# A change to a kernel

A Trainium2 kernel in raw Bass. Each change is traced through the code before it is run; then its result is given, and at the end why.

## The inputs

From the reference program:

~~~python
kernel_name = 'mk_adaln_d1_jaxref_r4_60af2d'
~~~

The reference program's inputs, by name, type and shape:

~~~text
L0_attn_x: float32 [4, 2048, 256]
L0_attn_Wq: float32 [256, 256]
L0_attn_Wk: float32 [256, 256]
L0_attn_Wv: float32 [256, 256]
L0_attn_Wo: float32 [256, 256]
L0_attn_bo: float32 [256]
L0_attn_proj: float32 [16, 64, 16]
L0_ffn_router_prob: float32 [4, 512, 4]
L0_ffn_norm_w: float32 [256]
L0_ffn_norm_b: float32 [256]
L0_ffn_q_w: float32 [256, 256]
L0_ffn_q_b: float32 [256]
L0_ffn_k_w: float32 [256, 256]
L0_ffn_k_b: float32 [256]
L0_ffn_v_w: float32 [256, 256]
L0_ffn_v_b: float32 [256]
L0_ffn_o_w: float32 [256, 256]
L0_ffn_o_b: float32 [256]
L0_c: float32 [4, 256]
L0_wmod: float32 [256, 1536]
~~~

## The kernel

This version passes the check below. Parts that the changes do not touch are left out, as marked.

~~~python
from contextlib import ExitStack
import concourse.bass as bass
from concourse import mybir
F32 = mybir.dt.float32
F32R = mybir.dt.float32r
ALU = mybir.AluOpType
ACT = mybir.ActivationFunctionType
AX = mybir.AxisListType
P = 128
CH = 512
TPC = CH // P
PARTS = ((0, 0), (0, 1), (1, 0))
# ... lines 13 to 30 left out
def adaln_block(nc, x, Wq, Wk, Wv, Wo, bo, proj, norm_w, norm_b, q_w, q_b, k_w, k_b, v_w, v_b, o_w, o_b,
                cond, wmod, out):
    B, T, D = x.shape
    NH, NM, DK = proj.shape
    H2N, EXPERTS = 8, 4
    DH = D // H2N
    KD = D // P
    NT, NC = T // P, T // CH
    GR = NH * NM // P
    assert NC == EXPERTS and NT == NC * TPC and KD == 2 and GR == 8
    PHI = 1.0 / NM ** 0.5
    QS = 1.0 / DK ** 0.5
    SCALE = float(D) ** -0.5
# ... lines 44 to 52 left out
    NU = len(units)
    KT = T // P
    STEPS = KT // 2
    MAXU = TPC * NC
    SLOTS = len(stages) * STEPS
    QS6, KS6, PSUMS = 6, 6, 4
# ... lines 59 to 64 stand in the diff
    stream += [(u, i, kc) for u in range(1, NU) for i in range(TPC) for kc in range(NC)]
    last_of = {u: p for p, (u, _, _) in enumerate(stream)}
# ... lines 67 to 69 left out
    k_scr = nc.dram_tensor("k_scr", (2, D, T), F32, kind="Internal").ap()
    q_scr = nc.dram_tensor("q_scr", (2, D, T), F32, kind="Internal").ap()
    one_scr = nc.dram_tensor("one_scr", (KS6, T), F32, kind="Internal").ap()
    with ExitStack() as ctx:
        def sb(name, shape, dt=F32, stack=ctx):
            return stack.enter_context(nc.sbuf_tensor(name, shape, dt))
        def sem(name):
            return ctx.enter_context(nc.semaphore(name))
        X = sb("X", [P, NT, D])
# ... lines 79 to 81 left out
        WoG, BOG = sb("WoG", [P, KD, D]), sb("BOG", [P, D])
        W2T = sb("W2T", [P, KD, 3 * D])
        OWT = sb("OWT", [P, KD, D])
        OWG = sb("OWG", [P, KD, D])
        PB = sb("PB", [P, 2, 2, CH], F32R)
        MODB = sb("MODB", [P, B, 4, D])
        MODC = sb("MODC", [P, 2, KD, B])
        BO, VB, OB = sb("BO", [P, D]), sb("VB", [P, D]), sb("OB", [P, D])
        COLS = sb("COLS", [P, 4, KD])
        COLM = sb("COLM", [P, 2, 2])
        QBS = sb("QBS", [P, KD])
        ident = sb("ident", [P, P])
# ... lines 94 to 108 left out
        GS = sb("GS", [P, 2, 2, D], stack=s0)
        s0.close()
        s1 = ExitStack()
        QOP = sb("QOP", [97, QS6, CH], F32R, stack=s1)
        KOP = sb("KOP", [97, KS6, T], F32R, stack=s1)
# ... lines 114 to 122 left out
        N2 = sb("N2", [P, 2, 2 * NH], stack=s2)
        QKT = sb("QKT", [P, 2, 4, P], F32R, stack=s2)
        MXK, MXQ = sb("MXK", [P, NH], stack=s2), sb("MXQ", [P, NH], stack=s2)
# ... lines 126 to 137 left out
        PR = sb("PR", [P, 2, 2, 2, CH], stack=s5)
        TS0 = sb("TS0", [P, 2, 2, CH], stack=s5)
# ... lines 140 to 146 stand in the diff
        MXN = sb("MXN", [P, 2, 32])
        MXT = sb("MXT", [P, 2, 32])
        s3 = ExitStack()
        NUM = sb("NUM", [P, NC + 1, CH], stack=s3)
        s3.close()
        DENS = sb("DENS", [P, CH])
        KVS = DENS[:].rearrange("p (a j n) -> p a j n", a=2, j=2)
        NUMS = sb("NUMS", [P, 2, CH])
        R = sb("R", [P, TPC, 2, 4, 2])
        RB = sb("RB", [P, TPC, 2, P])
        MT = sb("MT", [P, 2, CH])
        XSQ = sb("XSQ", [P, 2, NH * NM])
        PS = ctx.enter_context(nc.psum_tensor("PS", [P, 8, CH], F32))
        def bank(i, n=1):
            return PS[:, i:i + n, :].rearrange("p b n -> p (b n)")
        def out_ps(e):
            if e == 0:
                return bank(2, 2)
            return bank(0) if e == 1 else bank(1)[:, (0 if e == 2 else 4 * width[2]):][:, 0:TPC * width[e]]
        names = """w_in c_in vec_in pj_in id0 id_ok nb0 mh_ok mk0
                   wT wT_sb pT pT_sb sig sc_ok mod mod_sb setup_ok
# ... lines 168 to 176 stand in the diff
        shift = [S[f"shift{i}"] for i in range(QS6)]
# ... lines 178 to 184 left out
        def blocks(s):
            n0 = 3 * s + (1 if s > slot_of[0] else 0)
            return [(n0 + t, t) for t in ((0, 1, 2, 3) if expert[s] == 0 else (0, 1, 2))]
        def max_bank(p):
            return p % 3 if p >= INSIDE else 4 + p % 4
        def exps(b, p, n, w, q):
            return 2 * ((NU * b + first_of[p]) * STEPS + n * len(stages[p]) + w) + q + 1
        def score_bank(p, n, w, q):
            return 3 + (exps(0, p, n, w, q) - 1) % 3
        def sums(k):
# ... lines 195 to 202 stand in the diff
        def wait_all(eng, *waits):
            for s_, value in waits:
                eng.wait_ge(s_, value)
        @block.sync
        def _(sp):
            for w, src in enumerate((Wq, Wk, Wv, Wo, q_w, k_w, v_w, o_w)):
                sp.dma_start(WN[:, w], src.rearrange("(e p) d -> p e d", p=P)).then_inc(S["w_in"], 16)
            sp.dma_start(WM[:], wmod.rearrange("(k p) n -> p k n", p=P)).then_inc(S["c_in"], 16)
# ... lines 211 to 213 left out
            for dst, src in ((BO, bo), (VB, v_b), (OB, o_b)):
                sp.dma_start(dst[:], src.rearrange("(a n) -> a n", a=1).broadcast_to([P, D])).then_inc(S["vec_in"], 16)
# ... lines 216 to 218 left out
            sp.wait_ge(S["nb0"], 1)
# ... lines 220 to 222 left out
            sp.wait_ge(S["one_set"], 1)
            for i in range(KS6):
                sp.dma_start(one_scr[i:i + 1, :].rearrange("o (p n) -> (o p) n", n=DH), ones[0:T // DH, :]
                             ).then_inc(S["one_st"], 16)
            sp.wait_ge(S["one_st"], 16 * KS6)
# ... lines 228 to 232 left out
            def load_q(b, u):
                h, c = units[u]
                for r, half in ((0, 0), (32, 1), (64, 0)):
                    sp.dma_start(QOP[r:r + DH, u % QS6].bitcast(F32),
                                 q_scr[half, h * DH:(h + 1) * DH, c * CH:(c + 1) * CH]).then_inc(q_in[u % QS6], 16)
            def batch(b, last):
                for s in range(NC):
                    e = expert[s]
# ... lines 241 to 254 stand in the diff
                def load_k(h):
                    for r, half in ((0, 0), (32, 0), (64, 1)):
# ... lines 257 to 271 stand in the diff
                    for u in (2 * p + 1, 2 * p + 2):
                        if u < NU:
                            load_shift(u)
                    if p < len(stages) - 1:
                        wait_all(sp, (S["sc_b"], exps(b, p, STEPS - 1, len(stage) - 1, 1)))
# ... lines 277 to 282 left out
                for k, e in enumerate(results):
                    s = slot_of[e]
                    sp.wait_ge(S["fin"], NC * b + k + 1)
                    sp.dma_start(ov[:, bass.ds(b * NC + e, 1)].rearrange("p o t d -> p (o t) d"),
                                 X[:, slot(s)]).then_inc(st[s], 16)
# ... lines 288 to 298 left out
        def _(pool):
# ... lines 300 to 314 left out
            def low_h(b, t):
                n = b * NT + t
                wait_all(pool, (S["hT"], KD * (n + 1)), (S["hT_hi"], KD * (n + 1)))
                g.tensor_tensor(HTR[:, 1], HT[:], HTR[:, 0].bitcast(F32), ALU.subtract).then_inc(S["hT_lo"], 1)
            def first_norm(b, t, par, at):
                n = b * NT + t
                if at >= 2:
                    wait_all(pool, (S["xT"], n - 1))
                if at == 0 and b > 0:
                    wait_all(pool, (S["pv"], SLOTS * b))
                wait_all(pool, (S["rstd1"], n + 1))
                g.tensor_scalar(XH[:, par], X[:, t], MV1[:, par, 0:1], RSTD1[:, par:par + 1], ALU.subtract, ALU.mult
                                ).then_inc(S["xh"], 1)
            def norms(b, t, par):
                wait_all(pool, (S["sq"], b * NT + t + 1))
                sq = SQ[:].rearrange("p (h d) -> p h d", d=DK)
                for i, w in enumerate((8, 4, 2)):
                    g.tensor_tensor(sq[:, :, 0:w], sq[:, :, 0:w], sq[:, :, w:2 * w], ALU.add).then_inc(S["n2_half"], 1)
# ... lines 333 to 337 left out
            def prelude(b):
                rsqrt_tile(b, 0, 0)
                first_norm(b, 0, 0, 0)
# ... lines 341 to 346 stand in the diff
                low_h(b, 0)
                norms(b, 0, 0)
                low_h(b, 1)
            def batch(b):
                def rsqrt(cols, ready, signal, n):
                    wait_all(pool, (S[ready], n))
# ... lines 353 to 373 stand in the diff
                        s = it - 1
                        for op, m, ready, signal in ((ALU.mult, 2, "h2a", "h2m"), (ALU.add, 1, "h2m", "h2")):
                            wait_all(pool, (S[ready], (NC if ready == "h2a" else NC - 1) * b + s + 1))
                            g.tensor_tensor(Hh[:, slot(s)], Hh[:, slot(s)],
                                            MODB[:, bass.ds(b, 1), m, :].broadcast_to([P, TPC, D]), op
                                            ).then_inc(S[signal], 1)
                    if it < NC:
# ... lines 381 to 389 stand in the diff
                        own_g(g.tensor_tensor(Hh[:, slot(s), 0:m], Hh[:, slot(s), 0:m], OB[:, 0:m]
                                              .rearrange("p (o d) -> p o d", o=1).broadcast_to([P, TPC, m]), ALU.add))
                    elif step == 1:
# ... lines 393 to 400 stand in the diff
                for k in range(SLOTS):
                    stage = stages[k // STEPS]
                    pool.wait_ge(S["ex"], exps(b, k // STEPS, k % STEPS, len(stage) - 1, 1))
                    if k >= PSUMS:
                        pool.wait_ge(S["den2"], SLOTS // 2 * b + (k - PSUMS) // 2 + 1)
                    pair = PR[:, k % 2, 0:len(stage)]
                    g.tensor_tensor(sums(k)[:, 0:len(stage)], pair[:, :, 0], pair[:, :, 1], ALU.add
# ... lines 408 to 422 left out
        def _(act):
# ... lines 424 to 427 left out
            def modulated(b, t, at):
                n = b * NT + t
                waits = [(S["xT"], n + 1)]
                if at >= 1:
                    waits.append((S["qkv"], n))
                wait_all(act, *waits)
                for k in range(KD):
                    a.activation(HT[:, k], bank(5)[:, D + k * P:D + (k + 1) * P], ACT.Identity,
                                 bias=MODC[:, 0, k, bass.ds(b, 1)], scale=MODC[:, 1, k, bass.ds(b, 1)]
                                 ).then_inc(S["hT"], 1)
                    a.activation(HTR[:, 0, k], bank(5)[:, D + k * P:D + (k + 1) * P], ACT.Identity,
                                 bias=MODC[:, 0, k, bass.ds(b, 1)], scale=MODC[:, 1, k, bass.ds(b, 1)]
                                 ).then_inc(S["hT_hi"], 1)
            def project(b, t, at):
                n = b * NT + t
                act.wait_ge(S["qk"], n + 1)
                if at >= 1:
                    act.wait_ge(S["qkT"], n)
                a.activation(QK[:], bank(4), ACT.Copy).then_inc(S["qk_sb"], 1)
# ... lines 447 to 458 left out
            def values_out(b, t, par, at):
# ... lines 460 to 463 left out
                a.activation(V1[:, par], bank(5)[:, 0:D], ACT.Copy).then_inc(S["v_sb"], 1)
            def query_features(b, t, half):
                wait_all(act, (S["eqt"], 2 * (b * NT + t) + half + 1))
                a.activation(PHIQ[:, half * 4:half * 4 + 4, bass.ds(t * P, P)],
                             bank(6).rearrange("p (g n) -> p g n", g=4), ACT.Copy, bias=FAVOR_EPS * PHI,
                             scale=PHI).then_inc(S["phiq"], 1)
            def prelude(b):
# ... lines 471 to 475 left out
                modulated(b, 1, 1)
# ... lines 477 to 500 stand in the diff
                for it in range(NC + 3):
                    if it < NC:
# ... lines 503 to 506 left out
                        a.activation(DENS[:], bank(6), ACT.Copy).then_inc(S["den_sb"], 1)
                        for j in range(2):
# ... lines 509 to 511 left out
                            a.activation(NUMS[:, j], bank(4 + j), ACT.Copy).then_inc(S["num_sb"], 1)
# ... lines 513 to 515 left out
                        for i2 in range(2):
                            half = slice(2 * i2, 2 * i2 + 2)
                            src = R[:, half].rearrange("p i j q (h o) -> p (i j q h) o", o=1)
                            a.activation(RB[:, half].rearrange("p i j (g d) -> p (i j g) d", d=DK),
# ... lines 520 to 537 stand in the diff
                        for k in range(KD if e == 0 else 1):
                            weight, bias = ((COLM[:, e - 2, 0:1], COLM[:, e - 2, 1:2]) if e >= 2 else
                                            (COLS[:, 0, k:k + 1], COLS[:, 1, k:k + 1]))
                            a.activation(XNT[:, k], bank(k), ACT.Identity, bias=bias, scale=weight
                                         ).then_inc(S["xn_sb"], 1)
                def upper_rows(p):
# ... lines 544 to 547 left out
                    a.activation(CS[0:rows, 0], PS[2 * DH:2 * DH + rows, 6, :], ACT.Copy).then_inc(S["cs_up"], 1)
                    act.wait_ge(S["den2"], SLOTS // 2 * b + STEPS // 2 * (p + 1))
# ... lines 550 to 555 stand in the diff
                        act.wait_ge(S["pv"], SLOTS * b + k - 1)
                        act.wait_ge(S["psum_t"], SLOTS * b + k - 1)
                    for w in range(len(stages[p])):
                        for q in range(2):
                            act.wait_ge(S["sc_b"], exps(b, p, n, w, q))
                            a.activation(PR[:, k % 2, w, q], bank(score_bank(p, n, w, q)), ACT.Exp
# ... lines 562 to 577 left out
        def _(dve):
# ... lines 579 to 583 left out
            own(v.tensor_tensor(SC[:], SC[:], CT[:], ALU.mult))
            for k in range(KD):
# ... lines 586 to 592 stand in the diff
                    src = bank(w).rearrange("p (k n) -> p k n", k=KD)
                    for k in range(KD):
# ... lines 595 to 606 left out
                v.tensor_scalar(dst[:, :, o * D:(o + 1) * D], bank(w).rearrange("p (k n) -> p k n", k=KD), s, None,
                                ALU.mult).then_inc(S["wT_sb"], 1)
# ... lines 609 to 622 left out
            for b in range(B):
# ... lines 624 to 626 left out
                gate, t0, t1 = MODB[:, b, 0:4:3], GS[:, 0], GS[:, 1]
# ... lines 628 to 653 left out
            def stats_of(b, t, par):
                if t >= 2:
                    dve.wait_ge(S["xh"], b * NT + t - 1)
                return mark(v.bn_stats(STAT1[:, par], X[:, t]))
# ... lines 658 to 666 left out
            def low_qk(b, t):
                n = b * NT + t
                dve.wait_ge(S["qkT_sb"], n + 1)
                v.tensor_tensor(QKT[:, 1].rearrange("p a n -> p (a n)"), bank(4),
                                QKT[:, 0].bitcast(F32).rearrange("p a n -> p (a n)"), ALU.subtract
                                ).then_inc(S["qkT_lo"], 1)
            def heads(ap):
                return ap.rearrange("p (h m) -> p h m", m=NM)
            def largest(src, mx, ready, n):
                dve.wait_ge(ready, n + 1)
                return mark(v.tensor_reduce(mx[:], heads(src), AX.X, ALU.max))
            def with_norm(mx, n2, n, counted):
                dve.wait_ge(S["n2"], n + 1)
                dve.wait_ge(S["dve_own"], counted)
                return mark(v.scalar_tensor_tensor(mx[:], n2, 0.5, mx[:], ALU.mult, ALU.add))
            def shifted(src, mx, dst, counted, signal):
                dve.wait_ge(S["dve_own"], counted)
                v.tensor_tensor(heads(dst), heads(src),
                                mx[:].rearrange("p (h o) -> p h o", o=1).broadcast_to([P, NH, NM]),
                                ALU.subtract).then_inc(signal, 1)
            def batch(b):
                def tile(t, par, at):
                    n = b * NT + t
                    more = at < NT - 3
# ... lines 691 to 710 stand in the diff
                over_tiles(tile)
# ... lines 712 to 723 left out
                def maxima(p0, p1):
                    for p in range(p0, min(p1, NU * MAXU)):
                        u, i, kc = stream[p]
                        dve.wait_ge(S["am"], NU * MAXU * b + p + 1)
                        v.tensor_reduce(MXP[:, u % 2, i, kc:kc + 1], bank(max_bank(p)), AX.X, ALU.max
# ... lines 729 to 738 stand in the diff
                    if it < NC:
# ... lines 740 to 747 left out
                    if 1 <= it <= NC:
                        dve.wait_ge(S["rstd2"], g)
# ... lines 750 to 754 left out
                        v_ins.then_inc(S["h2a"], 1)
                    if it < NC:
                        if it > 0:
                            dve.wait_ge(S["yps"], 2 * g)
                        for i2 in range(2):
                            half = slice(i2 * 2 * P, (i2 + 1) * 2 * P)
                            dve.wait_ge(S["rT"], 2 * g + i2 + 1)
# ... lines 762 to 764 left out
                    if 2 <= it < NC + 2:
                        dve.wait_ge(S["rstd3"], g - 1)
                        if it > 2:
                            dve.wait_ge(S["x2T"], g - 2)
                        for i in range(TPC):
                            t = (it - 2) * TPC + i
                            m = D if expert[it - 2] == 0 else P
                            centred(X2[:, i, 0:m], Hh[:, t, 0:m], t).then_inc(S["x2"], 1)
# ... lines 773 to 780 stand in the diff
                            t = expert[it - 3] * TPC + 2 * i2
                            v.tensor_tensor(V2[:, t:t + 2], bank(i2).rearrange("p (t d) -> p t d", t=2),
                                            VB[:].rearrange("p (o d) -> p o d", o=1).broadcast_to([P, 2, D]), ALU.add
                                            ).then_inc(S["v2_sb"], 1)
                    if it == NC:
                        dve.wait_ge(S["h2a"], g)
# ... lines 787 to 791 left out
                    if it < NC:
                        if it == 0:
                            dve.wait_ge(S["xb"], NT * (b + 1))
                        for i2 in range(2):
                            dve.wait_ge(S["yps"], 2 * g + i2 + 1)
                            half = slice(it * TPC + 2 * i2, it * TPC + 2 * i2 + 2)
# ... lines 798 to 831 left out
            def result(b, k):
                e = results[k]
                s, m = slot_of[e], width[e]
                src = out_ps(e).rearrange("p (t d) -> p t d", t=TPC)
# ... lines 836 to 869 left out
        def _(pe):
            mm, tr = nc.tensor.matmul, nc.tensor.transpose
# ... lines 872 to 904 left out
            def x_transposes(b, t, par, at):
                n = b * NT + t
                pe.wait_ge(S["xh"], n + 1)
# ... lines 908 to 912 left out
            def project(b, t, at):
                n = b * NT + t
                pe.wait_ge(S["hT_lo"], n + 1)
                if at >= 1:
                    pe.wait_ge(S["qkT_lo"], n)
                for m, (x_, w_) in enumerate(PARTS):
                    for k in range(KD):
# ... lines 920 to 925 stand in the diff
                last.then_inc(S["qkv"], 1)
            def qk_transposes(b, t, at):
                n = b * NT + t
                pe.wait_ge(S["qk_sb"], n + 1)
                for q in range(4):
                    last = tr(bank(4)[:, q * P:(q + 1) * P], QK[:, q * P:(q + 1) * P], ident[:])
                last.then_inc(S["qkT"], 1)
            def query_features(b, t, half, at):
                n = b * NT + t
                if half == 0:
                    pe.wait_ge(S["expq"], n + 1)
                    if at >= 1:
                        pe.wait_ge(S["phiq"], 2 * n)
                else:
                    pe.wait_ge(S["phiq"], 2 * n + 1)
                for q in range(4):
                    last = tr(bank(6)[:, q * P:(q + 1) * P], XSQ[:, t % 2, (half * 4 + q) * P:(half * 4 + q + 1) * P], ident[:])
                last.then_inc(S["eqt"], 1)
# ... lines 944 to 954 left out
            def key_values(n, par, at):
                pe.wait_ge(S["phik"], n + 1)
                for a_ in range(2):
                    for j in range(2):
                        for q in range(4):
                            gr = 4 * j + q
                            W = V1[:, par, gr * 2 * DK:(gr + 1) * 2 * DK] if a_ == 0 else ones[:]
                            last = mm(bank(7)[32 * q:32 * q + 32, (2 * a_ + j) * P:(2 * a_ + j + 1) * P], W,
                                      PK[:, par, gr * P:(gr + 1) * P], start=at == 0 and a_ == 0 and j == 0,
                                      stop=at == NT - 1, skip_group_check=True, tile_position=(0, 32 * q))
                last.then_inc(S["kv"], 1)
            def batch(b, following):
                def tile(t, par, at):
# ... lines 968 to 985 stand in the diff
                pe.wait_ge(S["phiq"], 2 * NT * (b + 1))
# ... lines 987 to 991 left out
                pe.wait_ge(S["xq_sb"], NT * (b + 1))
                pe.wait_ge(S["v_sb"], NT * (b + 1))
                def maxima(p0, p1):
                    for p in range(p0, min(p1, NU * MAXU)):
                        u, i, kc = stream[p]
                        h, c = units[u]
                        if p % MAXU == 0:
                            pe.wait_ge(q_in[u % QS6], 48 * (SHN[u % QS6] * b + u // QS6 + 1))
                            if h > 0:
                                pe.wait_ge(S[f"k_in{h}"], 48 * (b + 1))
                        if u == 0 and i == 0:
                            pe.wait_ge(S[f"kf{kc}"], 48 * (b + 1))
                        if p == 0:
                            pe.wait_ge(S["x1"], 2 * NC * (b + 1))
                        back = 3 if p >= INSIDE else 4
                        if p >= back and p - back >= (INSIDE if p >= INSIDE else 0):
                            pe.wait_ge(S["am_rd"], NU * MAXU * b + p - back + 1)
                        mm(bank(max_bank(p)), QOP[0:96, u % QS6, i * P:(i + 1) * P],
                           KOP[0:96, h % KS6, kc * CH:(kc + 1) * CH], start=True, stop=True
                           ).then_inc(S["am"], 1)
                for it in range(NC + 3):
                    g = b * NC + it
                    if it < NC:
                        cols = slice(it * CH, (it + 1) * CH)
# ... lines 1016 to 1022 left out
                        for j in range(2):
                            if it > 0 and j == 0:
                                pe.wait_ge(S["mt"], 2 * g)
                            for q in range(4):
                                last = mm(bank(4 + j)[32 * q:32 * q + 32, :], NW[:, 4 * j + q],
                                          PHIQ[:, 4 * j + q, cols], start=True, stop=True,
                                          tile_position=(0, 32 * q))
# ... lines 1030 to 1037 left out
                    if it >= 3:
                        s = it - 3
                        e = expert[s]
                        ks = range(KD if e == 0 else 1)
                        pe.wait_ge(S["xn_sb"], (NC + 1) * b + s + (2 if s >= slot_of[0] else 1))
# ... lines 1043 to 1049 stand in the diff
                            last.then_inc(S["qp"], 1)
                    if it < NC:
                        for i in range(TPC):
                            for j in range(2):
                                if i % 2 == 0 and j == 0:
                                    pe.wait_ge(S["num_sb"], 2 * g + i // 2 + 1)
                                    pe.wait_ge(S["rb"], 2 * g + i // 2 + 1)
                                last = tr(bank(4 + i // 2)[:, (2 * j + i % 2) * P:][:, 0:P], RB[:, i, j], ident[:])
                            if i % 2 == 1:
                                last.then_inc(S["rT"], 1)
                    if it >= 3:
                        for i in range(TPC):
                            for k in ks:
                                last = mm(bank(i // 2)[:, i % 2 * D:(i % 2 + 1) * D], XNT[:, k, i * P:(i + 1) * P], W2T[:, k, 2 * D:],
                                          start=k == 0, stop=k == len(ks) - 1)
                            if i % 2 == 1:
                                last.then_inc(S["vp"], 1)
                    if it < NC:
                        pe.wait_ge(S["gated"], 2 * (b + 1))
# ... lines 1069 to 1076 left out
                    if 2 <= it < NC + 2:
                        pe.wait_ge(S["x2"], (g - 1) * TPC)
                        if it >= 3:
                            pe.wait_ge(S["v2_sb"], (g - 2) * 2)
                        for i in range(TPC):
                            for k in range(KD if expert[it - 2] == 0 else 1):
                                last = tr(bank(k)[:, i * P:(i + 1) * P], X2[:, i, k * P:(k + 1) * P], ident[:])
# ... lines 1084 to 1090 stand in the diff
                    m = width[e]
                    pe.wait_ge(S["at"], len(RECIPROCALS) * b + [z for z, _ in RECIPROCALS].index(e) + 1)
                    rows = min(m, P)
                    pe.wait_ge(S["am_rd"], NU * MAXU * (b + 1))
                    if k > 0:
                        pe.wait_ge(S["fin"], NC * b + k)
                    for i in range(TPC):
                        o = out_ps(e)[:, i * m:(i + 1) * m]
                        last = mm(o, NUM[0:rows, e, i * P:(i + 1) * P],
                                  OWG[0:rows, 0, 0:m], start=True, stop=True)
                    last.then_inc(S["ops"], 1)
                def score(k, w, q):
# ... lines 1103 to 1109 stand in the diff
                        pe.wait_ge(S["ex"], exps(b, p, n, w, q) - 3)
                    kt = 2 * n + q
                    mm(bank(score_bank(p, n, w, q)), KOP[:, units[u][0] % KS6, kt * P:(kt + 1) * P],
                       QOP[:, u % QS6], start=True, stop=True).then_inc(S["sc_b"], 1)
# ... lines 1114 to 1124 left out
                def denominators(m):
# ... lines 1126 to 1129 left out
                    for q in range(2):
                        for w in range(len(stages[p])):
                            r = 64 * q + 32 * w
# ... lines 1133 to 1139 stand in the diff
                    for i in range(4):
                        maxima(p0 + i, p0 + i + 1)
# ... lines 1142 to 1158 left out
                pe.wait_ge(S["ex"], 2 * NU * STEPS * (b + 1))
                pe.wait_ge(S["at"], len(RECIPROCALS) * (b + 1))
                if following is not None:
                    x_transposes(following, 0, 0, 0)
# ... lines 1163 to 1168 stand in the diff
                if following is not None:
                    qk_transposes(following, 0, 0)
# ... lines 1171 to 1176 stand in the diff
                batch(b, b + 1 if b < B - 1 else None)
_INS = ['L0_attn_x', 'L0_attn_Wq', 'L0_attn_Wk', 'L0_attn_Wv', 'L0_attn_Wo', 'L0_attn_bo', 'L0_attn_proj',
# ... lines 1179 to 1195 left out
~~~

## The check

Each version is built for the chip and then run in the instruction-level simulator with its race detector on. The run must end, and the outputs must be finite and agree with the reference within bounds. A version can fail by a data race, a semaphore race, a deadlock, NaN or inf, wrong values, a read of memory that it has not written, or a refusal by the build. The simulator fills memory that was never written with NaN and refuses most reads of bytes that still belong to an earlier tile.

## Change 1, to the kernel above

~~~diff
--- before.py
+++ after.py
@@ -59,6 +59,7 @@
     NQ = 3 * NC + 1
     QSN = [len(range(i, NQ, 3)) for i in range(3)]
     SHN = [len(range(i, NU, QS6)) for i in range(QS6)]
+    SHD = [len(range(i or QS6, NU, QS6)) for i in range(QS6)]
     LOOK, EARLY = 24, 4
     INSIDE = (NC - 1) * EARLY
     stream = [(0, i, kc) for kc in expert for i in range(TPC)]
@@ -140,7 +141,6 @@
         s5.close()
         X2 = sb("X2", [P, TPC, D])
         XNT = sb("XNT", [P, KD, CH])
-        TMP = sb("TMP", [P, 2, CH])
         QKS = sb("QKS", [P, 3, 2, CH], F32R)
         TS1 = sb("TS1", [P, 2, 2, CH])
         MXP = sb("MXP", [P, 2, TPC, NC])
@@ -168,9 +168,9 @@
                    x_first x_rest ve1 rstd1 xh xT hT hT_hi hT_lo qk qkv qk_sb sq v_sb n2 qkT qkT_sb qkT_lo xwk xwq xk_sb xq_sb expk expq
                    phik kv n2_half kv_sb eqt kvT phiq gated xb kw_ok
                    den den_sb num num_sb denT rec rb rT mt yps x1
-                   ve2 rstd2 ve3 rstd3 h2a h2m h2 x2 x2T xn_sb qp q_tmp q_hi q_lo scr0 scr1 scr2 vp v2_sb init_ok
+                   ve2 rstd2 ve3 rstd3 h2a h2m h2 x2 x2T xn_sb qp q_hi q_lo scr0 scr1 scr2 vp v2_sb init_ok
                    q_in0 q_in1 q_in2 q_in3 q_in4 q_in5 kf0 kf1 kf2 kf3 k_in1 k_in2 k_in3 k_in4 k_in5 k_in6 k_in7
-                   one_set one_st k_one am am_rd mxt shift0 shift1 shift2 shift3 shift4 shift5
+                   one_set one_st k_one am am_rd top top_ps top_sb mxt shift0 shift1 shift2 shift3 shift4 shift5
                    sc_b ex pv psum_t den2 cs_up c_out pool_own rcp at at_last base ops fin st0 st1 st2 st3 fin_n dve_own""".split()
         S = {n: sem(n) for n in names}
         q_in = [S[f"q_in{i}"] for i in range(QS6)]
@@ -195,8 +195,13 @@
             return (TS0, TS1)[k % PSUMS // 2][:, k % 2]
         def acc_rows(p):
             return DH * len(stages[p])
+        def qk_bias(t):
+            return QBS[:, t - 2:t - 1] if t >= 2 else COLS[:, 3, t:t + 1]
         def stored(b, n):
             return scr[n % 3], 32 * (QSN[n % 3] * b + n // 3 + 1)
+        def shifted_at(b, u):
+            i = u % QS6
+            return shift[i], 64 * (SHD[i] * b + len(range(i or QS6, u + 1, QS6)))
         def over_tiles(tile):
             for t in range(NT):
                 tile(t, t % 2, t)
@@ -241,14 +246,22 @@
                     for n, t in blocks(s):
                         dst, j = (k_scr, t) if t < 2 else (q_scr, t - 2)
                         sp.wait_ge(S["q_lo"], NQ * b + n + 1)
+                        if s == NC - 1 and t == 0:
+                            for r, half in ((0, 0), (32, 0), (64, 1)):
+                                sp.dma_start(KOP[r:r + DH, 0, e * CH:(e + 1) * CH].bitcast(F32),
+                                             QKS[0:DH, n % 3, half].bitcast(F32)).then_inc(S[f"kf{e}"], 16)
                         for half in range(2):
                             sp.dma_start(dst[half, j * P:(j + 1) * P, e * CH:(e + 1) * CH],
                                          QKS[:, n % 3, half].bitcast(F32)).then_inc(scr[n % 3], 16)
                     n0 = blocks(s)[0][0]
                     wait_all(sp, stored(b, n0), stored(b, n0 + 2))
-                    for r, half in ((0, 0), (32, 0), (64, 1)):
-                        sp.dma_start(KOP[r:r + DH, 0, e * CH:(e + 1) * CH].bitcast(F32),
-                                     k_scr[half, 0:DH, e * CH:(e + 1) * CH]).then_inc(S[f"kf{e}"], 16)
+                    if s < NC - 1:
+                        for r, half in ((0, 0), (32, 0), (64, 1)):
+                            sp.dma_start(KOP[r:r + DH, 0, e * CH:(e + 1) * CH].bitcast(F32),
+                                         k_scr[half, 0:DH, e * CH:(e + 1) * CH]).then_inc(S[f"kf{e}"], 16)
+                    if s == 0:
+                        sp.dma_start(KOP[96:97].bitcast(F32).rearrange("o s t -> o (s t)"),
+                                     one_scr.rearrange("(o s) t -> o (s t)", o=1)).then_inc(S["k_one"], 16)
                     for u in range(QS6):
                         if units[u][1] == e:
                             load_q(b, u)
@@ -257,15 +270,12 @@
                         sp.dma_start(KOP[r:r + DH, h % KS6].bitcast(F32),
                                      k_scr[half, h * DH:(h + 1) * DH, :]).then_inc(S[f"k_in{h}"], 16)
                 def load_shift(u):
-                    sp.wait_ge(S["mxt"], NU * b + u + 1)
+                    sp.wait_ge(S["mxt"], (NU - 1) * b + u)
                     for g in range(4):
                         dst = QOP[96:97, u % QS6, :].bitcast(F32).rearrange("o (t g n) -> o t g n", t=TPC, g=4)[:, :, g]
                         sp.dma_start(dst, MXT[32 * g:32 * g + TPC, u % 2, :]).then_inc(shift[u % QS6], 16)
                 wait_all(sp, *[stored(b, n) for n in range(NQ - 3, NQ)])
-                sp.dma_start(KOP[96:97].bitcast(F32).rearrange("o s t -> o (s t)"),
-                             one_scr.rearrange("(o s) t -> o (s t)", o=1)).then_inc(S["k_one"], 16)
                 load_k(1)
-                load_shift(0)
                 for h in range(2, KS6):
                     load_k(h)
                 for p, stage in enumerate(stages):
@@ -341,6 +351,7 @@
                 rsqrt_tile(b, 1, 1)
                 first_norm(b, 1, 1, 1)
                 rsqrt_tile(b, 2, 0)
+                first_norm(b, 2, 0, 2)
                 gate = MODB[:, bass.ds(b, 1), 0, :]
                 g.tensor_tensor(WoG[:], WoT[:], gate.broadcast_to([P, KD, D]), ALU.mult).then_inc(S["gated"], 1)
                 g.tensor_tensor(BOG[:], BO[:], gate.rearrange("p o d -> p (o d)"), ALU.mult).then_inc(S["gated"], 1)
@@ -353,21 +364,20 @@
                     g.tensor_tensor(RSTD[:, cols], VE[:, cols], minus_half[:, cols], ALU.pow).then_inc(S[signal], 1)
                 def tile(t, par, at):
                     n = b * NT + t
-                    if at < NT - 2:
-                        first_norm(b, t + 2, par, at + 2)
                     if at >= 2:
                         wait_all(pool, (S["kv"], n - 1))
                     wait_all(pool, (S["expk"], n + 1))
                     g.tensor_scalar(PK[:, par], XSK[:], FAVOR_EPS, PHI, ALU.add, ALU.mult).then_inc(S["phik"], 1)
                     if at < NT - 1:
                         norms(b, t + 1, 1 - par)
+                    if at < NT - 2:
+                        low_h(b, t + 2)
+                    src = X[:, t]
+                    wait_all(pool, (S["gated"], 2 * (b + 1)))
+                    g.tensor_tensor(src, src, BOG[:], ALU.add).then_inc(S["xb"], 1)
                     if at < NT - 3:
                         rsqrt_tile(b, t + 3, 1 - par)
-                    wait_all(pool, (S["xh"], n + 1), (S["gated"], 2 * (b + 1)))
-                    src = X[:, bass.ds(t, 1)].rearrange("p t d -> p (t d)")
-                    g.tensor_tensor(src, src, BOG[:], ALU.add).then_inc(S["xb"], 1)
-                    if at < NT - 2:
-                        low_h(b, t + 2)
+                        first_norm(b, t + 3, 1 - par, at + 3)
                 over_tiles(tile)
                 for it in range(NC + 1):
                     if 1 <= it < NC:
@@ -381,9 +391,11 @@
                         rsqrt(slot(it), "ve2", "rstd2", NC * b + it + 1)
                     if it >= 1:
                         rsqrt(slot(it - 1), "ve3", "rstd3", NC * b + it)
+                wait_all(pool, (S["x2"], NT * (b + 1)))
                 own_g = Chain(pool, S["pool_own"])
                 own_g.enter(b, PER_P)
                 gate = MODB[:, bass.ds(b, 1), 3, :]
+                own_g(g.tensor_tensor(OWG[:], OWT[:], gate.broadcast_to([P, KD, D]), ALU.mult))
                 def output_base(e, step):
                     s, m = slot_of[e], width[e]
                     if step == 0:
@@ -393,8 +405,6 @@
                         own_g(g.tensor_tensor(Hh[:, slot(s)], Hh[:, slot(s)], gate.broadcast_to([P, TPC, D]), ALU.mult))
                     else:
                         g.tensor_tensor(X[:, slot(s)], X[:, slot(s)], Hh[:, slot(s)], ALU.add).then_inc(S["base"], 1)
-                wait_all(pool, (S["q_lo"], NQ * (b + 1)))
-                own_g(g.tensor_tensor(OWG[:], OWT[:], gate.broadcast_to([P, KD, D]), ALU.mult))
                 for e in results[:-1]:
                     for step in range(3):
                         output_base(e, step)
@@ -477,24 +487,22 @@
             def batch(b):
                 def tile(t, par, at):
                     n = b * NT + t
-                    if at >= 1:
-                        query_features(b, t - 1, 0)
+                    if at < NT - 1:
+                        project(b, t + 1, at + 1)
                     act.wait_ge(S["xk_sb"], n + 1)
                     a.activation(XSK[:], XSK[:], ACT.Exp).then_inc(S["expk"], 1)
                     if at < NT - 1:
-                        project(b, t + 1, at + 1)
-                    if at < NT - 1:
                         squares(b, t + 1, at + 1)
-                    if at < NT - 1:
                         values_out(b, t + 1, 1 - par, at + 1)
-                    if at < NT - 1:
                         transposed(b, t + 1, at + 1)
+                    if at < NT - 2:
+                        modulated(b, t + 2, at + 2)
+                    if at >= 1:
+                        query_features(b, t - 1, 0)
+                    act.wait_ge(S["xq_sb"], n + 1)
+                    a.activation(XSQ[:, par], XSQ[:, par], ACT.Exp).then_inc(S["expq"], 1)
                     if at >= 1:
                         query_features(b, t - 1, 1)
-                    if at < NT - 2:
-                        modulated(b, t + 2, at + 2)
-                    act.wait_ge(S["xq_sb"], n + 1)
-                    a.activation(XSQ[:, par], XSQ[:, par], ACT.Exp).then_inc(S["expq"], 1)
                 over_tiles(tile)
                 query_features(b, NT - 1, 0)
                 query_features(b, NT - 1, 1)
@@ -520,18 +528,11 @@
                                          src.broadcast_to([P, 4 * 2 * 4, DK]), ACT.Copy).then_inc(S["rb"], 1)
                     if it >= 3:
                         for n, t in blocks(it - 3):
-                            j = t % 2
                             act.wait_ge(S["qp"], NQ * b + n + 1)
-                            if n >= 2:
-                                act.wait_ge(S["q_lo"], NQ * b + n - 1)
                             if n >= 3:
                                 act.wait_ge(*stored(b, n - 3))
-                            if t >= 2:
-                                kw = dict(bias=QBS[:, j:j + 1], scale=SCALE)
-                            else:
-                                kw = dict(bias=COLS[:, 3, j:j + 1])
-                            a.activation(TMP[:, n % 2], bank(2 + n % 2), ACT.Identity, **kw).then_inc(S["q_tmp"], 1)
-                            a.activation(QKS[:, n % 3, 0], bank(2 + n % 2), ACT.Identity, **kw).then_inc(S["q_hi"], 1)
+                            a.activation(QKS[:, n % 3, 0], bank(2 + n % 2), ACT.Identity, bias=qk_bias(t)
+                                         ).then_inc(S["q_hi"], 1)
                     if 2 <= it < NC + 2:
                         act.wait_ge(S["x2T"], b * NC + it - 1)
                         e = expert[it - 2]
@@ -550,6 +551,8 @@
                     if p >= 1:
                         act.wait_ge(S["c_out"], len(stages) * b + p)
                     a.activation(CS[0:rows, 1], PS[2 * DH:2 * DH + rows, 7, :], ACT.Copy).then_inc(S["cs_up"], 1)
+                act.wait_ge(S["top_ps"], b + 1)
+                a.activation(QOP[96:97, 0, :], PS[96:97, 7, :], ACT.Copy).then_inc(S["top_sb"], 1)
                 for k in range(SLOTS):
                     p, n = k // STEPS, k % STEPS
                     if k >= 2:
@@ -586,7 +589,7 @@
                 for b in range(B):
                     v.tensor_copy(SCB[:, k, b], SC[:, k, b:b + 1].broadcast_to([P, P])).then_inc(S["sc_ok"], 1)
             dests = [(W1T, 0, QS), (W1T, 1, QS), (WvT, 0, 1.0), (WoT, 0, 1.0),
-                     (W2T, 0, 1.0), (W2T, 1, 1.0), (W2T, 2, 1.0), (OWT, 0, 1.0)]
+                     (W2T, 0, SCALE), (W2T, 1, 1.0), (W2T, 2, 1.0), (OWT, 0, 1.0)]
             for w, (dst, o, s) in enumerate(dests):
                 dve.wait_ge(S["wT"], w + 1)
                 if w < 2:
@@ -691,20 +694,20 @@
                     k1 = largest(bank(0, 2), MXK, S["xwk"], n)
                     if at == 1:
                         dve.wait_ge(S["x_rest"], 16 * (NC - 1) * (b + 1))
-                    if more:
-                        s1 = stats_of(b, t + 3, 1 - par)
                     k2 = with_norm(MXK, N2[:, par, NH:], n, k1)
                     if at >= 1:
                         dve.wait_ge(S["phik"], n)
                     shifted(bank(0, 2), MXK, XSK[:], k2, S["xk_sb"])
+                    q1 = largest(bank(2, 2), MXQ, S["xwq"], n)
+                    if more:
+                        s1 = stats_of(b, t + 3, 1 - par)
+                    q2 = with_norm(MXQ, N2[:, par, :NH], n, q1)
                     if more:
                         s2 = aggregate(1 - par, s1)
-                    q1 = largest(bank(2, 2), MXQ, S["xwq"], n)
+                    if at < NT - 1:
+                        low_qk(b, t + 1)
                     if more:
                         variance(1 - par, s2)
-                    if at < NT - 1:
-                        low_qk(b, t + 1)
-                    q2 = with_norm(MXQ, N2[:, par, :NH], n, q1)
                     if at >= 1:
                         dve.wait_ge(S["eqt"], 2 * (n - 1))
                     shifted(bank(2, 2), MXQ, XSQ[:, par], q2, S["xq_sb"])
@@ -729,10 +732,15 @@
                                         ).then_inc(S["am_rd"], 1)
                         if p == last_of[u]:
                             dve.wait_ge(S["am_rd"], NU * MAXU * b + p + 1)
+                            if u == 0:
+                                v.tensor_reduce(MXN[:, 0, 0:TPC], MXP[:, 0], AX.X, ALU.max, negate=True
+                                                ).then_inc(S["top"], 1)
+                                continue
+                            if u == 2:
+                                dve.wait_ge(S["top_ps"], b + 1)
                             own(v.tensor_reduce(MXN[:, u % 2, 0:TPC], MXP[:, u % 2], AX.X, ALU.max, negate=True))
-                            if u >= 2:
-                                i2 = (u - 2) % QS6
-                                dve.wait_ge(shift[i2], 64 * (SHN[i2] * b + (u - 2) // QS6 + 1))
+                            if u >= 3:
+                                dve.wait_ge(*shifted_at(b, u - 2))
                             v.transpose(MXT[:, u % 2], MXN[:, u % 2]).then_inc(S["mxt"], 1)
                 for it in range(NC + 3):
                     g = b * NC + it
@@ -773,8 +781,9 @@
                     if it >= 3:
                         for n, t in blocks(it - 3):
                             dve.wait_ge(S["q_hi"], NQ * b + n + 1)
-                            v.tensor_tensor(QKS[:, n % 3, 1], TMP[:, n % 2], QKS[:, n % 3, 0].bitcast(F32),
-                                            ALU.subtract).then_inc(S["q_lo"], 1)
+                            v.scalar_tensor_tensor(QKS[:, n % 3, 1], bank(2 + n % 2), qk_bias(t),
+                                                   QKS[:, n % 3, 0].bitcast(F32), ALU.add, ALU.subtract
+                                                   ).then_inc(S["q_lo"], 1)
                     if it >= 3:
                         for i2 in range(2):
                             dve.wait_ge(S["vp"], 2 * (NC * b + it - 3) + i2 + 1)
@@ -920,6 +929,8 @@
                         last = mm(bank(4), HTR[:, x_, k], W1T[:, w_, k], start=m == 0 and k == 0,
                            stop=m == len(PARTS) - 1 and k == KD - 1)
                 last.then_inc(S["qk"], 1)
+            def project_values(b, t, at):
+                n = b * NT + t
                 pe.wait_ge(S["hT"], KD * (n + 1))
                 for k in range(KD):
                     last = mm(bank(5)[:, 0:D], HT[:, k], WvT[:, k], start=k == 0, stop=k == KD - 1)
@@ -968,18 +979,21 @@
                     n = b * NT + t
                     pe.wait_ge(S["qkT_lo"], n + 1)
                     feature_scores(n, at, 0, 1, "xwk", "xk_sb")
+                    if at >= 2:
+                        query_features(b, t - 2, 1, at - 2)
+                    if at < NT - 1:
+                        project(b, t + 1, at + 1)
                     feature_scores(n, at, 2, 0, "xwq", "xq_sb")
+                    if at < NT - 1:
+                        project_values(b, t + 1, at + 1)
+                        qk_transposes(b, t + 1, at + 1)
                     if at >= 1:
                         query_features(b, t - 1, 0, at - 1)
-                    if at < NT - 1:
-                        project(b, t + 1, at + 1)
-                        qk_transposes(b, t + 1, at + 1)
-                    if at >= 1:
-                        query_features(b, t - 1, 1, at - 1)
                     if at < NT - 2:
                         x_transposes(b, t + 2, par, at + 2)
                     key_values(n, par, at)
                 over_tiles(tile)
+                query_features(b, NT - 2, 1, NT - 2)
                 query_features(b, NT - 1, 0, NT - 1)
                 query_features(b, NT - 1, 1, NT - 1)
                 pe.wait_ge(S["kv_sb"], b + 1)
@@ -1043,7 +1057,7 @@
                         for n, t in blocks(s):
                             j, w = t % 2, (1 if t < 2 else 0)
                             if n >= 2:
-                                pe.wait_ge(S["q_hi"], NQ * b + n - 1)
+                                pe.wait_ge(S["q_lo"], NQ * b + n - 1)
                             for k in ks:
                                 last = mm(bank(2 + n % 2), W2T[:, k, w * D + j * P:w * D + (j + 1) * P], XNT[:, k],
                                           start=k == 0, stop=k == len(ks) - 1)
@@ -1084,7 +1098,7 @@
                         last.then_inc(S["x2T"], 1)
                     if it >= 4:
                         maxima((it - 4) * EARLY, (it - 3) * EARLY)
-                pe.wait_ge(S["q_hi"], NQ * (b + 1))
+                pe.wait_ge(S["q_lo"], NQ * (b + 1))
                 pe.wait_ge(S["v2_sb"], 2 * NC * (b + 1))
                 def output(k):
                     e = results[k]
@@ -1103,7 +1117,7 @@
                     p, n = k // STEPS, k % STEPS
                     u = first_of[p] + w
                     if n == 0 and q == 0:
-                        pe.wait_ge(shift[u % QS6], 64 * (SHN[u % QS6] * b + u // QS6 + 1))
+                        pe.wait_ge(*((S["top_sb"], b + 1) if u == 0 else shifted_at(b, u)))
                     if k == 0 and q == 0:
                         pe.wait_ge(S["am_rd"], NU * MAXU * b + INSIDE)
                     elif k > 1 or exps(0, p, n, w, q) > 3:
@@ -1133,7 +1147,13 @@
                             last = mm(PS[r:r + DH, 7, :], ones[:], sums(2 * m + q)[:, w], start=n == 0,
                                       stop=n == STEPS - 2, tile_position=(0, r))
                     last.then_inc(S["den2"], 1)
-                maxima((NC - 1) * EARLY, LOOK)
+                maxima(INSIDE, MAXU + 3)
+                pe.wait_ge(S["top"], b + 1)
+                for i in range(TPC):
+                    last = mm(PS[96:97, 7, i * P:(i + 1) * P], MXN[:, 0, i:i + 1], ident[:], start=True, stop=True,
+                              tile_position=(0, 96))
+                last.then_inc(S["top_ps"], 1)
+                maxima(MAXU + 3, LOOK)
                 pe.wait_ge(S["k_one"], 16 * (b + 1))
                 for k in range(SLOTS):
                     p0 = LOOK + 4 * k
@@ -1163,6 +1183,7 @@
                 last_output(0)
                 if following is not None:
                     project(following, 0, 0)
+                    project_values(following, 0, 0)
                 for i in range(1, TPC):
                     last = last_output(i)
                 last.then_inc(S["ops"], 1)
@@ -1171,6 +1192,7 @@
                     x_transposes(following, 1, 1, 1)
             x_transposes(0, 0, 0, 0)
             project(0, 0, 0)
+            project_values(0, 0, 0)
             qk_transposes(0, 0, 0)
             x_transposes(0, 1, 1, 1)
             for b in range(B):
~~~

### Trace

1. Diff, hunk by hunk.
- `SHD` is added: per-slot DMA-shift counts that skip unit 0.
- `TMP` is removed from the allocations between `XNT` and `QKS`, 4 KiB per partition.
- Semaphores: `q_tmp` goes; `top`, `top_ps`, `top_sb` come.
- Helpers `qk_bias` and `shifted_at` are added.
- SP: head 0 of the last `kf` chunk loads from `QKS`; `k_one` moves to `s == 0`; `load_shift(0)` goes and the `mxt` count drops to `NU - 1` per batch.
- Pool: `first_norm` and `low_h` move, the `xh` wait goes, and `OWG` is made earlier behind `x2` instead of `q_lo`.
- ACT: tile order changes, `q_hi` comes without `TMP`, and a new copy goes to `QOP[96:97, 0]`.
- DVE: `W2T` part 0 is scaled by `SCALE`, the statistics are reordered, unit 0 goes to `top`, and `q_lo` reads PSUM.
- PE: `project` is split, tile order changes, `q_lo` replaces `q_hi`, and four `top` matmuls write bank 7.

2. `SHD` and `shifted_at`. For slot 0 the range starts at 6, so u=6 gives `len(range(6, 7, 6))` = 1, and u=12 gives 2. For slot 1, u=1 gives 1 and u=7 gives 2. `load_shift` sends four DMAs of 16, which is 64 per unit. The callers use `2 * p + 1` and `2 * p + 2`, so unit 0 is never sent. `mxt` counts units 1 upward, so unit u waits for u in batch 0. The counts agree.

3. Removing `TMP`: does any overlay depend on its 4 KiB? The sizes come from D=256 (KD=2, P=128), TPC=4 and CH=512. `PR` is 2·2·2·512·4 = 16384 bytes and `TS0` is 2·2·512·4 = 8192, both on `stack=s5`. Then `s5.close()` hands the space back, and the tensors after it start where `PR` started.
- Before: `X2` 0–4096, `XNT` 4096–8192, `TMP` 8192–12288, `QKS` (3·2·512·4 = 12288) 12288–24576, `TS1` 24576–32768. `PR` is 0–16384 and `TS0` is 16384–24576. `TS1` began exactly at the end of `TS0`.
- After: `QKS` 8192–20480, `TS1` 20480–28672. `TS0` still ends at 24576, so `TS0` and `TS1` share 20480–24576.
- The opening of `s5` stands in lines left out. Anything else on `s5` ahead of `PR` would already have overlapped `TS1` before the change, so the exact fit of 24576 supports this layout.

4. Are `TS0` and `TS1` live together? `return (TS0, TS1)[k % PSUMS // 2][:, k % 2]` with PSUMS=4 gives these slices of 4096 bytes:
- k=0: `TS0[:, 0]`, 16384–20480.
- k=1: `TS0[:, 1]`, 20480–24576.
- k=2: `TS1[:, 0]`, 20480–24576 after the change.
- k=3: `TS1[:, 1]`, 24576–28672.

So `sums(1)` and `sums(2)` are the same bytes.

5. Does a wait keep the Pool write of k=2 behind the PE read of k=1? Pool waits `ex` for slot k, and then only `if k >= PSUMS:` does it wait `den2`. At k=2 there is no `den2` wait. PE reads in `denominators(0)`: `sums(2 * m + q)[:, w]` for q=0,1, that is `sums(0)` and `sums(1)`.
Could `ex` order it? It counts ACT exponentials. ACT's waits for k=2 are `pv >= 1` and `psum_t >= 1`, together with `sc_b`; none of the printed ones names `den2`. `psum_t` is what Pool itself signals. Only a placement of `denominators(0)` before the scores of slot 2 would order the pair, and that placement lies in lines left out. `denominators(0)` needs slot 1's sums, hence slot 1's exponentials, while the score pipeline runs ahead with three banks (3, 4, 5).
A middle trip repeats it: k=6 waits `den2 >= (6-4)//2 + 1` = 2, so m=0 and m=1 are done; but `sums(6)` lands on the bytes of `sums(5)`, which m=2 (`den2` = 3) reads. The wait is one too small for the shared bytes. The window of four slots was sized for four separate buffers.

6. The other new overlays: `QKS` now covers the second half of `PR` and `TS0[:, 0]`. Its readers include DMAs counted by `stored`, and SP waits for the last three blocks before `load_k(1)`. ACT and Pool write there only after batch scores begin. This is the same kind of overlap as before, a few KiB lower.

7. The top-of-unit-0 path. `max_bank` uses banks 4–7 for p < 12 and 0–2 from p = 12. Bank 7 was last used at p=11, and `top` follows the reduction at p=15. Matmul: lhsT `MXN[:, 0, i:i+1]` is 128×1, the moving operand is `ident`, and the output is [1,128] at partition 96, matching `(0, 96)`. ACT copies after `top_ps`; PE's first score of unit 0 waits `top_sb`. The u=2 overwrite of `MXN[:, 0]` waits `top_ps`. Rounding in the F32R store shifts one query's scores uniformly, so softmax cancels it. Order closes at `pe.wait_ge(*((S["top_sb"], b + 1) if u == 0 ...`.

8. `q_lo`: one tensor input in PSUM, one in SBUF, and a [P,1] scalar, which VectorE accepts. DVE waits `q_hi`, so ACT's read of the bank is finished, and PE refills only after `q_lo` of n-2. No bank conflict. Scaling: W2T part 0 holds `SCALE`; the former activation added `QBS` after its scale, so the result is unchanged.

9. Deadlock in the tile loop, middle t. PE runs `query_features(b, t - 2, 1)`, needing `phiq` from ACT tile t-1; `project(t+1)` needs `qkT_lo` of t; `qk_transposes(t+1)` needs `qk_sb`, which ACT now issues first. DVE's `low_qk(t+1)` needs ACT's `transposed`, which precedes its `xq_sb` wait. DVE's `eqt >= 2(n-1)` is met by PE's early `query_features(t-2, 1)`. No cycle appears in the printed lines. At the end PE adds `query_features(b, NT - 2, 1)`, which matches ACT's tile NT-1.

10. `x2` counts TPC per expert chunk, NT per batch, so Pool's new wait is reachable. The `dve_own` total per batch falls by one; whether a constant holds that total is in left-out lines.

11. Weighing. The riskiest fault is the lost 4 KiB: `TS1` slides under `TS0`, so Pool's write of `sums(2)` and PE's read of `sums(1)` hit the same bytes with only the four-slot `den2` wait. With the race detector on, that is expected before the denominators could show as wrong values. The residual doubt is the unseen opening of `s5` and the placement of `denominators`. The forecast is a data race.

Verdict before the run: it fails with a data race (chance of passing: 17 in 100).

### Result

The version deadlocked.

~~~text
DeadlockException: Deadlock detected!
simulate(): machine quiescent with 24 timeline(s) still parked — deadlock:
  core 0 I-100: parked on SemWait { wait: SyncWait { sync_type: semaphore, id: 175, ant_name: Some("q_lo"), wait_mode: sem_ge_imm, wait_value: Some(1), wait_reg: None }, receive_overhead_ns: 0 }
  core 0 I-1353: parked on SemWait { wait: SyncWait { sync_type: semaphore, id: 163, ant_name: Some("ve2"), wait_mode: sem_ge_imm, wait_value: Some(4), wait_reg: None }, receive_overhead_ns: 35 }
  core 0 I-14700: parked on SemWait { wait: SyncWait { sync_type: semaphore, id: 175, ant_name: Some("q_lo"), wait_mode: sem_ge_imm, wait_value: Some(1), wait_reg: None }, receive_overhead_ns: 29 }
[cut]
~~~

## Trying a fix

The printed part (the rest is cut) shows two waits for `q_lo` >= 1 and one for `ve2` >= 4. The latter is Pool's `rsqrt` at `it` = 3. At `it` = 3 PE sends blocks 0 and 1, then waits `q_lo` >= 1 for block 2. DVE cannot send it: its earlier section waits `rT` >= 2 * 3 + 1, which PE sends after all blocks. The changed `q_hi` to `q_lo` wait set this off. Restoring it would let PE overwrite the bank DVE now reads, so with PE's order kept DVE must serve `q_lo` before `rT`; ACT already copies `RB` before its blocks. Steps 3 to 5 also found that `TS1` likely slid under `TS0`. `NUMS`, 4096 bytes and dead during scoring, can fill that gap.

~~~diff
--- before.py
+++ after.py
@@ -143,4 +143,5 @@
         XNT = sb("XNT", [P, KD, CH])
         QKS = sb("QKS", [P, 3, 2, CH], F32R)
+        NUMS = sb("NUMS", [P, 2, CH])
         TS1 = sb("TS1", [P, 2, 2, CH])
         MXP = sb("MXP", [P, 2, TPC, NC])
@@ -152,5 +153,4 @@
         DENS = sb("DENS", [P, CH])
         KVS = DENS[:].rearrange("p (a j n) -> p a j n", a=2, j=2)
-        NUMS = sb("NUMS", [P, 2, CH])
         R = sb("R", [P, TPC, 2, 4, 2])
         RB = sb("RB", [P, TPC, 2, P])
@@ -762,4 +762,10 @@
                                 own(v_ins)
                         v_ins.then_inc(S["h2a"], 1)
+                    if it >= 3:
+                        for n, t in blocks(it - 3):
+                            dve.wait_ge(S["q_hi"], NQ * b + n + 1)
+                            v.scalar_tensor_tensor(QKS[:, n % 3, 1], bank(2 + n % 2), qk_bias(t),
+                                                   QKS[:, n % 3, 0].bitcast(F32), ALU.add, ALU.subtract
+                                                   ).then_inc(S["q_lo"], 1)
                     if it < NC:
                         if it > 0:
@@ -779,10 +785,4 @@
                             m = D if expert[it - 2] == 0 else P
                             centred(X2[:, i, 0:m], Hh[:, t, 0:m], t).then_inc(S["x2"], 1)
-                    if it >= 3:
-                        for n, t in blocks(it - 3):
-                            dve.wait_ge(S["q_hi"], NQ * b + n + 1)
-                            v.scalar_tensor_tensor(QKS[:, n % 3, 1], bank(2 + n % 2), qk_bias(t),
-                                                   QKS[:, n % 3, 0].bitcast(F32), ALU.add, ALU.subtract
-                                                   ).then_inc(S["q_lo"], 1)
                     if it >= 3:
                         for i2 in range(2):
~~~

DVE now answers each `q_hi` with `q_lo` before it waits for `rT`, so PE can finish the blocks and reach the transposes. No count changes. `NUMS` puts `TS1` back at 24576 and adds no bytes; `NUM` (10240 bytes) then lies over `DENS`, `R`, `RB` and most of `MT`, 10496 bytes in all, and `MT` is idle while `NUM` is used. Left-out waits, or a fault that the deadlock hid, are the remaining risk; a pass is somewhat more likely than not. Chance of passing: 62 in 100.

The patched version failed with a data race.

~~~text
RaceCondition: Single-core race (core 0)
WRITE(TS0) without proper synchronization with prior op READ(QKS) that updates scr2 to 112, but this WRITE only waited on scr2 >= 96. The prior op is SDMA packets on HWDGE queue of SP (qSPDynamicHW) engines 0,1,2,3,4,5,6,7,8,9,10,11,12,13,14,15 (#91 on engine 0).
Prior Instruction I-164 :  SP DMACopy wait:S[q_lo]>=12 out=[dt.float32@k_scr_set+263168:[[2048, 128], [1, 512]]] in=[dt.float32@QKS_set+2048:[[3072, 128], [1, 512]]] queue=qSPDynamicHW mode=Copy oob_is_err=True cce_op=AluOpType.bypass single_packet=False ant_dge_precooked=True  update:S[scr2]+=16
Current Instruction I-1377 :  PL TensorTensor wait:S[ex]>=2 out=[dt.float32@TS0_set:[[2048, 128], [1, 512]]] in=[dt.float32@PR_set:[[4096, 128], [1, 512]], dt.float32@PR_set+512:[[4096, 128], [1, 512]]] op=AluOpType.add  update:S[psum_t]++1
~~~

### A second try, on top of the first

The deadlock is gone; this race was hidden by it. I-1377 is Pool's `sums(0)`, written to `TS0[:, 0]` at 16384 to 20480. Without `TMP`, those bytes are also `QKS` slot 2. I-164 is SP's DMA of half 0 of block 11 from that slot: it waits `q_lo` >= 12 and brings `scr2` to 112, while the Pool write is behind 96 only. Earlier, `k_one` and unit 0's shift followed SP's wait for the last three blocks, and so did the scores. The change moved both away. `PR[:, 1]`, parts of which ACT writes from slot 1 on, equally covers `QKS` slots 0 and 1, read for blocks 12 and 10. ACT must therefore wait for all three stores before its first exponential. Pool is then ordered too, through `ex`; a Pool wait alone would leave `PR` exposed.

~~~diff
--- before.py
+++ after.py
@@ -554,4 +554,5 @@
                 act.wait_ge(S["top_ps"], b + 1)
                 a.activation(QOP[96:97, 0, :], PS[96:97, 7, :], ACT.Copy).then_inc(S["top_sb"], 1)
+                wait_all(act, *[stored(b, n) for n in range(NQ - 3, NQ)])
                 for k in range(SLOTS):
                     p, n = k // STEPS, k % STEPS
~~~

The wait asks for `scr2` >= 128 in batch 0, which counts both halves of block 11, and for the full counts of the other two slots. SP issues these stores once `q_lo` comes, before anything that needs an exponential, so no cycle arises. The head 0 loads from `QKS` are covered by PE's `kf` waits. What remains is a later race in the score phase, in the overlay of `NUM` on `MT` or in the second batch; a pass is likelier than not. Chance of passing: 66 in 100.

The patched version passed the check.

The pass confirms both cures; it was not run on a chip. "ACT must therefore wait for all three stores before its first exponential" overstates: slot 0 writes only `PR[:, 0]`. There ACT needs no wait, Pool needs slot 2's store, and ACT needs that of `QKS` slot 0 by `k == 1`. That overlap is given up, as is copying `MT` ahead of `q_lo` at `it` = 3. The `NUMS` hunk guessed at left-out lines and is not proven alone.

## Why change 1 failed

A wait cannot be met when its increment stands behind another wait that the waiting queue itself serves later. The rule comes from the code. Before, ACT's `q_hi` for the first two blocks needed nothing that DVE does behind its `rT` wait. The Trainium skill's PSUM page calls VectorE's queue strict FIFO and keeps MATMULs in program order, so a chip would hang too. The second fault's rule: SP's wait orders other engines only through what SP signals after it.

The trace in hindsight. Step 8 is where it went wrong: "PE refills only after `q_lo` of n-2. No bank conflict." It checked bank safety, not whether `q_lo` could arrive. Step 9 searched for cycles only in the tile loop. Running `it` = 3 on PE and DVE would have shown the cycle.

The overlap of `TS0` and `TS1` in steps 3 to 5 is sound arithmetic, and the race fits that layout, but no run had the two on the same bytes up to the scores: the deadlock came first, then `NUMS` kept them apart. Whether the pair would race rests on where `denominators(0)` stands.

Step 6's close, "the same kind of overlap as before", was false: it noted SP's `stored` waits, but not that the change had cut their link to PE's first score. The patched version gives ACT these waits itself.

To carry over. When a wait moves to a semaphore raised by another engine, as here from `q_hi` to `q_lo`, run the first loop trip that has all the parts on both engines, and check that nothing the new producer waits for ahead of that increment comes later on the waiting queue. When a load moves ahead of a wait, or a load behind the wait is removed, list which engines were ordered by that wait only through the load.
